# A change to a kernel

A Trainium2 kernel in raw Bass for eight cores. Each change is traced through the code before it is run; then its result is given, and at the end why.

## The inputs

The reference program's inputs, by name, type and shape, before any split over the cores:

~~~text
x: float32 [32, 256, 256]
cond_1024: float32 [32, 256]
L0_cond_router_w: float32 [8, 256]
L0_cond_router_t_w: float32 [8, 256]
L0_cond_router_bias: float32 [8]
L0_cond_sw1: float32 [512, 256]
L0_cond_sw3: float32 [512, 256]
L0_cond_sw2: float32 [256, 512]
L0_cond_rw1: float32 [8, 128, 256]
L0_cond_rw2: float32 [8, 256, 128]
L1_cond_Wx: float32 [256, 256]
L1_cond_Wh: float32 [256, 256]
L1_cond_b: float32 [256]
~~~

## The kernel

This version passes the check below. Parts that the changes do not touch are left out, as marked.

~~~python
from contextlib import ExitStack
import concourse.bass as bass
from concourse import mybir
F32 = mybir.dt.float32
F32R = mybir.dt.float32r
F16 = mybir.dt.float16
ALU = mybir.AluOpType
ACT = mybir.ActivationFunctionType
AX = mybir.AxisListType
P = 128
CORES = 8
BATCH, TIME, DIM = 32, 256, 256
SEQS = BATCH // CORES
EXPERTS = 8
HIDDEN_SHARED = 512
KT = DIM // P
STEPS = 64
CHUNKS = TIME // STEPS
TOK = STEPS * SEQS
SHARED = HIDDEN_SHARED // P
BLOCKS = SHARED + EXPERTS
TILES = 2 * SHARED + EXPERTS
EPS = 1e-9
Z_SCALE = 2.0 ** 8
COND = 0
RW = COND + KT * SEQS
RT = RW + KT * EXPERTS
RB = RT + KT * EXPERTS
RANK = RB + EXPERTS
EYE = RANK + EXPERTS
WH = EYE + P
S_COLS = WH + KT * DIM
ROUTE_TILES = [(0, TOK // P), (TOK // P, CHUNKS * TOK // P)]
LATER_TILES = ROUTE_TILES[1][1] - ROUTE_TILES[1][0]
LOGIT_CHUNKS = [(0, 1), (1, 3), (3, 4)]
LOGIT_OPS, ROUTER_OPS = 2, 25
UP_BANKS = 3
UNITS = ("T0 T1 T2 T3 T4 T5 D0 T6 T7 D1 T8 D2 T9 D3 T10 T11 D4 T12 D5 T13 D6 T14 D7 T15 "
         "D8 D9 D10 D11").split()
UNIT_COLS = KT * P
UNIT_MMS = 6
CHUNK_MMS = len(UNITS) * UNIT_MMS
WX = len(UNITS) * UNIT_COLS
W_COLS = WX + KT * DIM
EDGES = [0, 1, *range(2, W_COLS // UNIT_COLS + 1, 2)]
PIECES = [(a * UNIT_COLS, b * UNIT_COLS) for a, b in zip(EDGES, EDGES[1:])]
X_AFTER = 5
LOW_ROW = 32
BIAS_MMS = KT
INPUT_MMS = BIAS_MMS * 3 * KT
INPUT_LAG = 3
AHEAD, BEHIND = 2, 4
WARM_UPS = 9
def plan():
# ... lines 55 to 57 left out
    c = 1
    for t in range(TIME - 1):
        free = RATE + (t < MORE_STEPS)
        for n in range(1, CHUNKS):
            whole, lagged = len(blocks[n]) == CHUNK_MMS, blocks[n] and blocks[n][-1] + INPUT_LAG <= t
            if whole and len(inputs[n]) < (BIAS_MMS + INPUT_MMS if lagged else BIAS_MMS):
                inputs[n] += [t] * INPUT_RATE
                free -= INPUT_RATE
        for _ in range(free):
            if len(blocks[c]) == CHUNK_MMS and c + 1 < CHUNKS:
                c += 1
            (blocks[c] if len(blocks[c]) < CHUNK_MMS else idle).append(t)
    assert all(inputs[n][-1] <= n * STEPS - 3 for n in range(1, CHUNKS))
    return blocks, inputs, idle
RATE, INPUT_RATE = 3, 2
MORE_STEPS = 8
BLOCK_STEPS, INPUT_STEPS, IDLE_STEPS = plan()
def work_tables(c):
    pe, act, dve = {}, {}, {}
    tile_step = {}
    for mm, t in enumerate(BLOCK_STEPS[c]):
        unit, n = UNITS[mm // UNIT_MMS], mm % UNIT_MMS
        pe.setdefault(t, []).append((unit[0], int(unit[1:]), n))
        if unit[0] == "T" and n == UNIT_MMS - 1:
            tile_step[int(unit[1:])] = t
    made = []
# ... lines 84 to 103 left out
    for n, t in enumerate(INPUT_STEPS[c]):
        pe.setdefault(t, []).append(("I", n, 0))
    return pe, act, dve
PE_WORK, ACT_WORK, DVE_WORK = zip(*([{}] * 3 if c == 0 else work_tables(c) for c in range(CHUNKS)))
FIRST_PE = (
# ... lines 109 to 112 left out
FIRST_ACT = (
    "x0 w0 router w1 w2 w3 w4 squash0 copy_logits0 x1 w5 x2 squash1 scores0 high0 w6 x3 squash2 high1 "
    "copy_logits1 w7 w8 w9 squash3 copy_logits2 high2 w10 w11 high3 w12 scores1 squash4 squash5 w13 w14 "
    "squash6 bias high4 high5 squash7 w15 wh high6 high7 squash8 high8 squash9 high9 squash10 squash11 "
    "high10 high11 residual_high0 residual_high1"
).split()
FIRST_DVE = (
# ... lines 120 to 122 left out
    "first_route11 first_route12 first_route13 first_route14 half_silu3 first_route15 product3 "
    "first_route16 low2 first_route17 first_route18 later_route0 first_route19 later_route1 first_route20 "
    "low3 first_route21 first_route22 later_route2 first_route23 later_route3 first_route24 later_route4 "
    "later_route5 split_gates later_route6 later_route7 later_route8 later_route9 product4 product5 "
    "later_route10 bias low4 low5 product6 product7 low_w15 low6 low7 product8 wh later_route11 low8 "
    "product9 later_route12 later_route13 later_route14 low9 product10 later_route15 later_route16 "
    "product11 low10 later_route17 low11 later_route18 later_route19 later_route20 later_route21 "
    "later_route22 residual0 residual1 later_route23 residual_low0 later_route24 residual_low1 copy_gates"
).split()
FIRST_POOL = (
    "low_w2 low_w3 low_w5 low_w6 low_w7 low_w8 low_w9 low_w10 low_w11 low_w12 low_w13 low_w14"
).split()
def parted(step):
    what = step.rstrip("0123456789")
    return what, int(step[len(what):] or 0)
OUT_SLOTS = (4, 8)
LATE_STEPS = 8
EARLY_SLOTS = (STEPS - LATE_STEPS + 2, STEPS - LATE_STEPS + 4)
def moe_rnn(nc, x_in, w_in, s_in, b_in, scratch, out):
    with ExitStack() as ctx:
        def sb(name, shape, dt=F32):
            return ctx.enter_context(nc.sbuf_tensor(name, shape, dt))
        def pb(name, shape):
            return ctx.enter_context(nc.psum_tensor(name, shape, F32))
        def sem(name):
            return ctx.enter_context(nc.semaphore(name))
        probe = sb("probe", [P, 1])
        w_raw = sb("w_raw", [P, W_COLS])
        w_hi = sb("w_hi", [P, W_COLS], F32R)
        w_lo = sb("w_lo", [P, W_COLS], F32R)
        small = sb("small", [P, S_COLS])
        x = sb("x", [P, CHUNKS, KT, TOK])
        x_hi = sb("x_hi", [P, CHUNKS, KT, TOK], F32R)
        x_lo = sb("x_lo", [P, CHUNKS, KT, TOK], F32R)
        x1 = [sb(f"x1_{p}", [P, KT, TOK]) for p in range(2)]
        x1_hi = sb("x1_hi", [P, KT, TOK], F32R)
        x1_lo = sb("x1_lo", [P, KT, TOK], F32R)
        gate_bc = [sb(f"gate_bc{p}", [P, TOK // P, EXPERTS, P]) for p in range(2)]
        g = [sb(f"g{i}", [P, TOK]) for i in range(BLOCKS)]
        u = [sb(f"u{i}", [P, TOK]) for i in range(2)]
        hs = [sb(f"hs{i}", [P, TOK]) for i in range(4)]
        hs_hi = [sb(f"hs_hi{i}", [P, TOK], F32R) for i in range(6)]
        hs_lo = [sb(f"hs_lo{i}", [P, TOK], F32R) for i in range(6)]
        cond_t = sb("cond_t", [P, KT, P])
        cond_s = sb("cond_s", [P, KT * SEQS])
        wh_hi = sb("wh_hi", [P, KT * DIM], F16)
        wh_lo = sb("wh_lo", [P, KT * DIM], F16)
        state_parts = [sb(f"state_parts{i}", [P, KT, 2 * SEQS], F16) for i in range(4)]
        h = [sb(f"h{p}", [P, KT, TOK]) for p in range(2)]
        b_raw = sb("b_raw", [LOW_ROW + 1, DIM])
        b_parts = sb("b_parts", [P, DIM], F32R)
        ones = sb("ones", [P, TOK], F32R)
        rw_pad = sb("rw_pad", [P, KT, P], F32R)
        t_bias = sb("t_bias", [P, EXPERTS])
        route_sb = sb("route_sb", [2 * EXPERTS, CHUNKS * TOK])
        comb_t = sb("comb_t", [LATER_TILES * EXPERTS, P])
        per_token = {n: sb(n, [P, CHUNKS * TOK // P, EXPERTS])
                     for n in ("logit", "score", "sel", "hit", "first", "second", "comb")}
        per_tile = {n: sb(n, [P, CHUNKS * TOK // P]) for n in ("top", "den", "inv", "big")}
        gate_twice = sb("gate_twice", [P, TOK // P, LOW_ROW + EXPERTS])
        gate_parts = sb("gate_parts", [LOW_ROW + EXPERTS, TOK], F32R)
        pick = sb("pick", [LOW_ROW + EXPERTS, EXPERTS], F32R)
        rec = [pb(f"rec{p}", [P, 512]) for p in range(2)]
        spare = [pb(f"spare{i}", [P, 512]) for i in range(2)]
        up = [pb(f"up{i}", [P, 512]) for i in range(UP_BANKS)]
        acc = pb("acc", [P, KT, TOK])
        logit_banks = [rec[0], spare[0], rec[1]]
        turned = spare[1]
        first_gates, later_gates = rec[0], spare[0]
        spread = [bank_[:, n * TOK:(n + 1) * TOK] for bank_ in (rec[0], *spare, rec[1])
                  for n in range(2)]
        probe_set = sem("probe_set")
        small_loaded = sem("small_loaded")
        wh_loaded = sem("wh_loaded")
        b_loaded = sem("b_loaded")
        x_loaded = [sem(f"x_loaded{c}") for c in range(CHUNKS)]
        w_loaded = [sem(f"w_loaded{i}") for i in range(len(PIECES))]
        comb_stored = sem("comb_stored")
        picks_made = sem("picks_made")
        picks_cleared = sem("picks_cleared")
        gate_twice_cleared = sem("gate_twice_cleared")
        gate_hi_done = sem("gate_hi_done")
        gate_lo_done = sem("gate_lo_done")
        gate_spread = sem("gate_spread")
        gate_loaded = [sem(f"gate_loaded{c}") for c in range(CHUNKS)]
# ... lines 208 to 240 left out
        ones_set = sem("ones_set")
        b_hi_done = sem("b_hi_done")
        b_lo_done = sem("b_lo_done")
        first_high_done = sem("first_high_done")
        z_done = sem("z_done")
        h_hi_done = sem("h_hi_done")
        h_done = sem("h_done")
        h_lo_done = sem("h_lo_done")
        out_done = sem("out_done")
        block = ctx.enter_context(nc.Block())
        def z(t, m=None, steps=1):
            bank, at = rec[(t // STEPS) % 2], (t % STEPS) * SEQS
            if m is not None:
                return bank[:, m * TOK + at:m * TOK + at + steps * SEQS]
            return bank[:, 0:KT * TOK].rearrange("p (m n) -> p m n", m=KT)[:, :, at:at + SEQS]
        def state_columns(t):
            return slice((t % STEPS) * SEQS, (t % STEPS + 1) * SEQS)
        def high_part(t):
            return state_parts[(t - 1) % 4][:, :, SEQS:2 * SEQS]
        def low_part(t):
            return state_parts[t % 4][:, :, 0:SEQS]
        def up_bank(c, tile):
            return up[(c * TILES + tile) % UP_BANKS][:, 0:TOK]
        def weight_piece(col):
            return next(i for i, (a, b) in enumerate(PIECES) if a <= col < b)
        @block.sync
        def _(sp):
            sp.dma_start(x[:, 0], x_in[:, 0]).then_inc(x_loaded[0], 16)
            for n, (a, b) in enumerate(PIECES):
                sp.dma_start(w_raw[:, a:b], w_in[:, a:b]).then_inc(w_loaded[n], 16)
                if X_AFTER <= n + 1 < X_AFTER + CHUNKS - 1:
                    c = n + 2 - X_AFTER
                    sp.dma_start(x[:, c], x_in[:, c]).then_inc(x_loaded[c], 16)
            sp.dma_start(small[:, WH:], s_in[:, WH:]).then_inc(wh_loaded, 16)
            sp.wait_ge(b_cleared, 2)
            for row in (0, LOW_ROW):
                sp.dma_start(b_raw[row:row + 1, :], b_in).then_inc(b_loaded, 16)
            def gates_out():
                sp.wait_ge(comb_copied, 1)
                sp.dma_start(scratch[:, :], comb_t[:, :]).then_inc(comb_stored, 16)
                sp.wait_ge(comb_stored, 16)
            def gates_in(c):
                rows = scratch[(c - 1) * 2 * EXPERTS:c * 2 * EXPERTS, :].rearrange("(o r) n -> o (r n)", o=1)
                sp.dma_start(gate_bc[c % 2][:, :, :, :].rearrange("p s e n -> p (s e n)"),
                             rows.broadcast_to([P, EXPERTS * TOK])).then_inc(gate_loaded[c], 16)
            def store(c, k, cols):
                sp.dma_start(out[:, c, k, cols], x1[c % 2][:, k, cols]).then_inc(out_stored, 16)
            gates_out()
            gates_in(1)
            gates_in(2)
            for c in range(CHUNKS - 1):
                if 1 <= c and c + 2 < CHUNKS:
                    sp.wait_ge(hs_done, (c + 1) * BLOCKS)
                    gates_in(c + 2)
                for k in range(KT):
                    sp.wait_ge(out_done, c * KT + k + 1)
                    store(c, k, slice(0, TOK))
            late = TOK - LATE_STEPS * SEQS
            for k in range(KT):
                sp.wait_ge(out_done, (CHUNKS - 1) * KT + k + 1)
                store(CHUNKS - 1, k, slice(0, late))
            sp.wait_ge(out_done, CHUNKS * KT + 1)
            store(CHUNKS - 1, slice(0, KT), slice(late, TOK))
            sp.wait_ge(out_stored, 16 * (KT * CHUNKS + 1))
        @block.tensor
        def _(pe):
            def mm(dst, w, v, start=False, stop=False):
                return pe.matmul(dst, w, v, start=start, stop=stop, skip_group_check=True)
            def time_bias():
                pe.wait_ge(cond_tiled, 1)
                for k in range(KT):
                    ins = mm(turned[:, 0:EXPERTS], cond_t[:, k, :],
                             small[:, RT + k * EXPERTS:RT + (k + 1) * EXPERTS], k == 0, k == KT - 1)
                ins.then_inc(t_bias_done, 1)
            def logits(n):
                a, b = LOGIT_CHUNKS[n]
                pe.wait_ge(rw_lo_done, 1)
                pe.wait_ge(x_lo_done, b)
                dst = logit_banks[n][:, 0:(b - a) * TOK].rearrange("p (c n) -> p c n", c=b - a)
                for part in (x_hi, x_lo):
                    for k in range(KT):
                        ins = mm(dst, rw_pad[:, k, :], part[:, a:b, k, :], part is x_hi and k == 0,
                                 part is x_lo and k == KT - 1)
                ins.then_inc(route_done, 1)
            def turn_logits(i):
                pe.wait_ge(t_bias_copied, 1)
                if i == 0:
                    pe.wait_ge(route_copied, 1)
                else:
                    pe.wait_ge(route_copied, len(LOGIT_CHUNKS))
                    pe.wait_ge(router_step[0], LOGIT_OPS)
                for n in range(*ROUTE_TILES[i]):
                    ins = pe.transpose(turned[:, n * 2 * EXPERTS:(n + 1) * 2 * EXPERTS],
                                       route_sb[:, n * P:(n + 1) * P],
                                       small[0:2 * EXPERTS, EYE:EYE + 2 * EXPERTS])
                ins.then_inc(turned_done, 1)
# ... lines 337 to 349 left out
            def spread_gates(n):
# ... lines 351 to 359 left out
                for e in (2 * n, 2 * n + 1):
                    rows = pick[:, e:e + 1].broadcast_to([LOW_ROW + EXPERTS, P])
                    ins = mm(spread[e], rows, gate_parts[:, :], e % 2 == 0, True)
                ins.then_inc(gate_spread, 1)
            def weights_ready(col):
                pe.wait_ge(w_lo_done[weight_piece(col)], 1)
            def parts_ready(part, half, col):
                if half == 0 and part == 0:
                    pe.wait_ge(w_hi_done, weight_piece(col) + 1)
                if half == 0 and part == 2:
                    weights_ready(col)
            def up_wait(c, i):
                back, prev = divmod(c * TILES + i - UP_BANKS, TILES)
                if back >= 0:
                    if prev >= 2 * SHARED:
                        pe.wait_ge(act_done, back * BLOCKS + prev - SHARED + 1)
                    elif prev % 2:
                        pe.wait_ge(hs_done, back * BLOCKS + prev // 2 + 1)
                    else:
                        pe.wait_ge(u_done, back * SHARED + prev // 2 + 1)
            def up_mm(c, i, n):
                part, k = divmod(n, KT)
                if n == 0:
                    up_wait(c, i)
                col = UNITS.index(f"T{i}") * UNIT_COLS + k * P
                if c == 0:
                    parts_ready(part, k, col)
                    if i == 0 and k == 0 and part < 2:
                        pe.wait_ge((x_hi_done, x_lo_done)[part], 1)
                w = w_lo if part == 2 else w_hi
                v = x_lo if part == 1 else x_hi
                ins = mm(up_bank(c, i), w[:, col:col + P], v[:, c, k, :], n == 0, n == UNIT_MMS - 1)
                if n == UNIT_MMS - 1:
                    ins.then_inc(up_done, 1)
# ... lines 394 to 409 left out
            def bias_mm(c, m):
                if c == 0 and m == 0:
                    pe.wait_ge(ones_set, 1)
                    pe.wait_ge(b_lo_done, 1)
                    pe.wait_ge(hs_done, BLOCKS)
                mm(rec[c % 2][:, m * TOK:(m + 1) * TOK], b_parts[:, m * P:(m + 1) * P], ones[:, :], m == 0)
            def input_mm(c, n):
                k, part, m = n // (3 * KT), n // KT % 3, n % KT
                col = WX + k * DIM + m * P
                if part == 0 and m == 0:
                    if c == 0:
                        weights_ready(col)
                    pe.wait_ge(x1_hi_done, c * KT + k + 1)
                if part == 2 and m == 0:
                    pe.wait_ge(x1_lo_done, c * KT + k + 1)
                w = w_lo if part == 1 else w_hi
                v = x1_lo if part == 2 else x1_hi
                ins = mm(rec[c % 2][:, m * TOK:(m + 1) * TOK], w[:, col:col + P], v[:, k, :])
                if n == INPUT_MMS - 1:
                    ins.then_inc(input_done, 1)
            def moe(c, t):
                for what, i, n in PE_WORK[c].get(t, ()):
                    if what == "T":
                        up_mm(c, i, n)
                    if what == "D":
                        down_mm(c, i, n)
                    if what == "I" and i < BIAS_MMS:
                        bias_mm(c, i)
                    elif what == "I":
                        input_mm(c, i - BIAS_MMS)
            def wh(part, k, m):
                return part[:, k * DIM + m * P:k * DIM + (m + 1) * P]
            def start_state():
                pe.wait_ge(wh_loaded, 16)
                pe.wait_ge(cond_scaled, 1)
                for m in range(KT):
                    for k in range(KT):
                        mm(z(0, m), small[:, WH + k * DIM + m * P:WH + k * DIM + (m + 1) * P],
                           cond_s[:, k * SEQS:(k + 1) * SEQS])
            def weights_low(t):
                if t + 2 < TIME:
                    pe.wait_ge(h_hi_done, t + 2)
                else:
                    pe.wait_ge(h_done, t + 1)
                for m in range(KT):
                    for k in range(KT):
                        mm(z(t + 1, m), wh(wh_lo, k, m), high_part(t)[:, k, :])
            def weights_high(t):
                pe.wait_ge(h_lo_done, t + 1)
                if (t + 2) % STEPS:
                    for m in range(KT):
                        for k in range(KT):
                            ins = mm(z(t + 1, m, 2), wh(wh_hi, k, m), state_parts[t % 4][:, k, :])
                else:
                    for m in range(KT):
                        for k in range(KT):
                            ins = mm(z(t + 1, m), wh(wh_hi, k, m), low_part(t)[:, k, :])
                ins.then_inc(z_done, 1)
                if (t + 2) % STEPS == 0 and t + 2 < TIME:
                    first_high(t + 1)
            def first_high(t):
                for m in range(KT):
                    for k in range(KT):
                        ins = mm(z(t + 1, m), wh(wh_hi, k, m), high_part(t)[:, k, :])
                ins.then_inc(first_high_done, 1)
            pe.wait_ge(ones_set, 1)
            for _ in range(WARM_UPS):
                mm(acc[:, :, :], ones[:, 0:P],
                   ones[:, :].rearrange("p (o n) -> p o n", o=1).broadcast_to([P, KT, TOK]), True)
            for what, n in map(parted, FIRST_PE):
                if what == "time_bias":
# ... lines 481 to 498 left out
                    start_state()
                if what == "inputs":
                    for mm_ in range(INPUT_MMS):
                        input_mm(0, mm_)
            moe(1, -2)
            pe.wait_ge(wh_lo_done, 1)
            pe.wait_ge(h_done, 1)
            first_high(0)
            moe(1, -1)
            for t in range(TIME - 1):
                weights_low(t)
                weights_high(t)
                for c in range(1, CHUNKS):
                    moe(c, t)
                for _ in range(IDLE_STEPS.count(t)):
                    mm(spare[0][:, 0:TOK], ones[:, 0:P], ones[:, :], True)
        @block.scalar
        def _(act):
            def split_w(n):
                a, b = PIECES[n]
                act.wait_ge(w_loaded[n], 16)
                if a < WX:
                    act.copy(w_hi[:, a:b], w_raw[:, a:b]).then_inc(w_hi_done, 1)
                else:
                    act.activation(w_hi[:, a:b], w_raw[:, a:b], ACT.Copy, scale=Z_SCALE).then_inc(w_hi_done, 1)
            def split_wh():
                act.wait_ge(wh_loaded, 16)
                act.activation(wh_hi[:, :], small[:, WH:WH + KT * DIM], ACT.Copy, scale=Z_SCALE).then_inc(wh_hi_done, 1)
            def split_x(c):
                act.wait_ge(x_loaded[c], 16)
                act.copy(x_hi[:, c], x[:, c]).then_inc(x_hi_done, 1)
            def split_router():
                act.wait_ge(rw_cleared, 1)
                act.wait_ge(small_loaded, 16)
                act.copy(rw_pad[:, :, 0:EXPERTS], small[:, RW:RW + KT * EXPERTS].rearrange("p (k e) -> p k e", k=KT)
                         ).then_inc(rw_hi_done, 1)
            def split_bias():
                act.wait_ge(b_cleared, 2)
                act.wait_ge(b_loaded, 32)
                act.activation(b_parts[0:LOW_ROW + 1, :], b_raw[:, :], ACT.Copy, scale=Z_SCALE).then_inc(b_hi_done, 1)
            def copy_logits(n):
                act.wait_ge(route_done, n + 1)
                a, b = (c * TOK for c in LOGIT_CHUNKS[n])
                act.copy(route_sb[:, a:b], logit_banks[n][0:2 * EXPERTS, 0:b - a]).then_inc(route_copied, 1)
            def scores(i):
                a, b = ROUTE_TILES[i]
                act.wait_ge(router_step[i], LOGIT_OPS)
                act.activation(per_token["score"][:, a:b, :], per_token["logit"][:, a:b, :], ACT.Sigmoid
                               ).then_inc(score_done, 1)
            def squash(c, b):
                tile = 2 * b if b < SHARED else b + SHARED
                act.wait_ge(up_done, c * TILES + tile + 1)
                if c > 0:
                    act.wait_ge(hs_done, (c - 1) * BLOCKS + b + 1)
                if b < SHARED:
                    ins = act.activation(g[b][:, :], up_bank(c, tile), ACT.Tanh, scale=0.5)
                else:
                    ins = act.activation(g[b][:, :], up_bank(c, tile), ACT.Gelu)
                ins.then_inc(act_done, 1)
            def high(c, b):
                act.wait_ge(hs_done, c * BLOCKS + b + 1)
                if c * BLOCKS + b >= 6:
                    act.wait_ge(block_done, c * BLOCKS + b - 5)
                act.copy(hs_hi[b % 6][:, :], hs[b % 4][:, :]).then_inc(hs_hi_done, 1)
            def high_x1(c, k):
                act.wait_ge(x1_done, c * KT + k + 1)
                if c > 0:
                    act.wait_ge(input_done, c)
                act.copy(x1_hi[:, k, :], x1[c % 2][:, k, :]).then_inc(x1_hi_done, 1)
            def moe(c, t):
                for what, b in ACT_WORK[c].get(t, ()):
                    if what == "squash":
                        squash(c, b)
                    if what == "high":
                        high(c, b)
                    if what == "high_x1":
                        high_x1(c, b)
            def state_high(t):
                if t == 1 or t % STEPS == 0 and t > 0:
                    act.wait_ge(first_high_done, t // STEPS + 1)
                act.activation(high_part(t), z(t), ACT.Tanh, scale=1.0 / Z_SCALE).then_inc(h_hi_done, 1)
            def state(t):
                if t > 0:
                    act.wait_ge(z_done, t)
                c = t // STEPS
                if t % STEPS == 0 and c >= 2:
                    act.wait_ge(out_done, (c - 1) * KT)
                act.activation(h[c % 2][:, :, state_columns(t)], z(t), ACT.Tanh, scale=1.0 / Z_SCALE
                               ).then_inc(h_done, 1)
            act.dma_start(small[:, 0:WH], s_in[:, 0:WH]).then_inc(small_loaded, 16)
            act.wait_ge(probe_set, 1)
            act.activation(probe[:, :], probe[:, :], ACT.Sigmoid)
            for what, n in map(parted, FIRST_ACT):
                if what == "router":
                    split_router()
                if what == "x":
                    split_x(n)
                if what == "w":
                    split_w(n)
                if what == "wh":
                    split_wh()
                if what == "bias":
                    split_bias()
                if what == "copy_logits":
                    copy_logits(n)
                if what == "scores":
                    scores(n)
                if what == "squash":
                    squash(0, n)
                if what == "high":
                    high(0, n)
                if what == "residual_high":
                    high_x1(0, n)
            act.wait_ge(input_done, 1)
            state_high(0)
            state(0)
            state_high(1)
            moe(1, -1)
            for t in range(TIME - 1):
                state(t + 1)
                if t + 2 < TIME - 1:
                    state_high(t + 2)
                for c in range(1, CHUNKS):
                    moe(c, t)
        @block.gpsimd
        def _(pool):
            pool.memset(probe[:, :], 0.0).then_inc(probe_set, 1)
            pool.memset(ones[:, :].bitcast(F32), 1.0).then_inc(ones_set, 1)
            pool.memset(rw_pad[:, :, :].bitcast(F32), 0.0).then_inc(rw_cleared, 1)
            pool.memset(b_parts[:, :].bitcast(F32), 0.0).then_inc(b_cleared, 1)
            pool.memset(b_raw[:, :], 0.0).then_inc(b_cleared, 1)
            pool.memset(pick[:, :].bitcast(F32), 0.0).then_inc(picks_cleared, 1)
            pool.memset(gate_twice[:, :, :], 0.0).then_inc(gate_twice_cleared, 1)
            def low_w(n):
                a, b = PIECES[n]
                pool.wait_ge(w_hi_done, n + 1)
                pool.tensor_tensor(w_lo[:, a:b], w_raw[:, a:b], w_hi[:, a:b].bitcast(F32), ALU.subtract
                                   ).then_inc(w_lo_done[n], 1)
            pool.wait_ge(small_loaded, 16)
            pool.tensor_copy(cond_t[:, :, :].rearrange("p k (t b) -> p k t b", b=SEQS),
                             small[:, COND:COND + KT * SEQS].rearrange("p (k o b) -> p k o b", k=KT, o=1)
                             .broadcast_to([P, KT, P // SEQS, SEQS])).then_inc(cond_tiled, 1)
            for _, n in map(parted, FIRST_POOL):
                low_w(n)
        @block.vector
        def _(dve):
            def low_w(n):
                a, b = PIECES[n]
                dve.wait_ge(w_hi_done, n + 1)
                if a < WX:
                    ins = dve.tensor_tensor(w_lo[:, a:b], w_raw[:, a:b], w_hi[:, a:b].bitcast(F32), ALU.subtract)
                else:
                    ins = dve.scalar_tensor_tensor(out=w_lo[:, a:b], in0=w_raw[:, a:b], scalar=Z_SCALE,
                                                   in1=w_hi[:, a:b].bitcast(F32), op0=ALU.mult, op1=ALU.subtract)
                ins.then_inc(w_lo_done[n], 1)
            def low_wh():
                dve.wait_ge(wh_hi_done, 1)
                dve.scalar_tensor_tensor(out=wh_lo[:, :], in0=small[:, WH:WH + KT * DIM], scalar=Z_SCALE,
                                         in1=wh_hi[:, :], op0=ALU.mult, op1=ALU.subtract).then_inc(wh_lo_done, 1)
            def low_x(c):
                dve.wait_ge(x_hi_done, c + 1)
                dve.tensor_tensor(x_lo[:, c], x[:, c], x_hi[:, c].bitcast(F32), ALU.subtract).then_inc(x_lo_done, 1)
            def each(v):
                p, n = v.shape
                return v.rearrange("p (t o) -> p t o", o=1).broadcast_to([p, n, EXPERTS])
            def per_expert(v, tiles):
                return v.rearrange("p (o e) -> p o e", o=1).broadcast_to([P, tiles, EXPERTS])
            def routing(i, op):
                a, b = ROUTE_TILES[i]
                n, done = b - a, router_step[i]
                v = {k: t[:, a:b, :] for k, t in per_token.items()} | {k: t[:, a:b] for k, t in per_tile.items()}
                parts = turned[:, a * 2 * EXPERTS:b * 2 * EXPERTS].rearrange("p (t e) -> p t e", t=n)
                bias, rank = (per_expert(small[:, at:at + EXPERTS], n) for at in (RB, RANK))
                if op == 0:
                    dve.wait_ge(turned_done, i + 1)
# ... lines 674 to 677 left out
                if op == 0:
                    ins = dve.tensor_tensor(v["logit"], parts[:, :, 0:EXPERTS], per_expert(t_bias[:, :], n), ALU.add)
                elif op == 1:
                    ins = dve.tensor_tensor(v["logit"], parts[:, :, EXPERTS:], v["logit"], ALU.add)
                elif op == 2:
                    ins = dve.tensor_tensor(v["sel"], v["score"], bias, ALU.add)
                elif op in (3, 9):
                    ins = dve.tensor_reduce(v["top"], v["sel"], AX.X, ALU.max)
# ... lines 686 to 693 left out
                elif op == 8:
                    ins = dve.scalar_tensor_tensor(out=v["sel"], in0=v["first"], scalar=-3.0e38, in1=v["sel"],
                                                   op0=ALU.mult, op1=ALU.add)
                elif op == 14:
                    ins = dve.tensor_tensor(v["second"], v["first"], v["second"], ALU.add)
                elif op == 15:
                    ins = dve.tensor_tensor(v["comb"], v["second"], v["score"], ALU.mult)
                elif op == 16:
                    ins = dve.tensor_reduce(v["den"], v["comb"], AX.X, ALU.add)
                elif op == 17:
                    ins = dve.tensor_scalar(v["inv"], v["den"], EPS, None, ALU.add)
                elif op == 18:
                    ins = dve.tensor_scalar(v["big"], v["den"], EPS, None, ALU.is_gt)
# ... lines 707 to 723 left out
            def split_gates():
                dve.wait_ge(comb_turned[0], 1)
                dve.tensor_copy(gate_parts[:, :], first_gates[0:LOW_ROW + EXPERTS, 0:TOK]).then_inc(gate_hi_done, 1)
                dve.wait_ge(gate_hi_done, 1)
                low = slice(LOW_ROW, LOW_ROW + EXPERTS)
                dve.tensor_tensor(gate_parts[low, :], first_gates[low, 0:TOK], gate_parts[low, :].bitcast(F32),
                                  ALU.subtract).then_inc(gate_lo_done, 1)
            def copy_gates():
                dve.wait_ge(comb_turned[1], 1)
                dve.tensor_copy(comb_t[:, :], later_gates[0:LATER_TILES * EXPERTS, 0:P]).then_inc(comb_copied, 1)
            def low_router():
                dve.wait_ge(rw_hi_done, 1)
                dve.tensor_tensor(rw_pad[:, :, EXPERTS:2 * EXPERTS],
                                  small[:, RW:RW + KT * EXPERTS].rearrange("p (k e) -> p k e", k=KT),
                                  rw_pad[:, :, 0:EXPERTS].bitcast(F32), ALU.subtract).then_inc(rw_lo_done, 1)
            def make_picks():
                dve.wait_ge(small_loaded, 16)
                dve.wait_ge(picks_cleared, 1)
                for row in (0, LOW_ROW):
                    rows = slice(row, row + EXPERTS)
                    dve.tensor_copy(pick[rows, :], small[rows, EYE + row:EYE + row + EXPERTS]).then_inc(picks_made, 1)
            def scale_condition():
                dve.wait_ge(small_loaded, 16)
                dve.tensor_scalar(cond_s[:, :], small[:, COND:COND + KT * SEQS], Z_SCALE, None, ALU.mult
                                  ).then_inc(cond_scaled, 1)
            def copy_time_bias():
                dve.wait_ge(t_bias_done, 1)
                dve.tensor_copy(t_bias[:, :], turned[:, 0:EXPERTS]).then_inc(t_bias_copied, 1)
            def low_bias():
                dve.wait_ge(b_hi_done, 1)
                rows = slice(LOW_ROW, LOW_ROW + 1)
                dve.scalar_tensor_tensor(out=b_parts[rows, :], in0=b_raw[rows, :], scalar=Z_SCALE,
                                         in1=b_parts[rows, :].bitcast(F32), op0=ALU.mult, op1=ALU.subtract
                                         ).then_inc(b_lo_done, 1)
            def half_silu(c, j):
                dve.wait_ge(act_done, c * BLOCKS + j + 1)
                if j >= 2:
                    dve.wait_ge(hs_done, c * BLOCKS + j - 1)
                dve.scalar_tensor_tensor(out=u[j % 2][:, :], in0=g[j][:, :], scalar=1.0, in1=up_bank(c, 2 * j),
                                         op0=ALU.add, op1=ALU.mult).then_inc(u_done, 1)
            def product(c, b):
                if c * BLOCKS + b >= 4:
# ... lines 766 to 781 left out
            def low(c, b):
                dve.wait_ge(hs_hi_done, c * BLOCKS + b + 1)
                if c * BLOCKS + b >= 6:
                    dve.wait_ge(block_done, c * BLOCKS + b - 5)
                dve.tensor_tensor(hs_lo[b % 6][:, :], hs[b % 4][:, :], hs_hi[b % 6][:, :].bitcast(F32), ALU.subtract
                                  ).then_inc(hs_lo_done, 1)
            def residual(c, m):
                if m == 0:
                    dve.wait_ge(block_done, (c + 1) * BLOCKS)
                    if c >= 2:
                        dve.wait_ge(out_stored, 16 * KT * (c - 1))
                dve.scalar_tensor_tensor(out=x1[c % 2][:, m, :], in0=acc[:, m, :], scalar=1.0 / 3.0, in1=x[:, c, m, :],
                                         op0=ALU.mult, op1=ALU.add).then_inc(x1_done, 1)
            def low_x1(c, k):
                dve.wait_ge(x1_hi_done, c * KT + k + 1)
                if c > 0:
                    dve.wait_ge(input_done, c)
                dve.tensor_tensor(x1_lo[:, k, :], x1[c % 2][:, k, :], x1_hi[:, k, :].bitcast(F32), ALU.subtract
                                  ).then_inc(x1_lo_done, 1)
            def moe(c, t):
                for what, b in DVE_WORK[c].get(t, ()):
                    if what == "half_silu":
                        half_silu(c, b)
                    if what == "product":
                        product(c, b)
                    if what == "low":
                        low(c, b)
                    if what == "residual":
                        residual(c, b)
                    if what == "low_x1":
                        low_x1(c, b)
            def add_states(c, ks, a, b):
                dve.wait_ge(h_done, c * STEPS + b)
                cols = slice(a * SEQS, b * SEQS)
                dve.tensor_tensor(x1[c % 2][:, ks, cols], x1[c % 2][:, ks, cols], h[c % 2][:, ks, cols], ALU.add
                                  ).then_inc(out_done, 1)
            def state_low(t):
                dve.wait_ge(h_done, t + 1)
                dve.tensor_tensor(low_part(t), h[(t // STEPS) % 2][:, :, state_columns(t)], high_part(t),
                                  ALU.subtract).then_inc(h_lo_done, 1)
            for what, n in map(parted, FIRST_DVE):
                if what == "pick":
                    make_picks()
                if what == "cond":
                    scale_condition()
                if what == "router":
                    low_router()
                if what == "time_bias":
                    copy_time_bias()
                if what == "bias":
                    low_bias()
                if what == "wh":
                    low_wh()
                if what == "low_x":
                    low_x(n)
# ... lines 837 to 841 left out
                    split_gates()
                if what == "copy_gates":
                    copy_gates()
                if what == "half_silu":
                    half_silu(0, n)
                if what == "product":
                    product(0, n)
                if what == "low":
                    low(0, n)
                if what == "residual":
                    residual(0, n)
                if what == "residual_low":
                    low_x1(0, n)
            state_low(0)
            for t in range(TIME - 1):
                c, s = divmod(t, STEPS)
                if t + 1 < TIME - 1:
                    state_low(t + 1)
                for n in range(1, CHUNKS):
                    moe(n, t)
                if c > 0 and s in OUT_SLOTS:
                    k = OUT_SLOTS.index(s)
                    add_states(c - 1, slice(k, k + 1), 0, STEPS)
                if c == CHUNKS - 1 and s in EARLY_SLOTS:
                    k = EARLY_SLOTS.index(s)
                    add_states(c, slice(k, k + 1), 0, STEPS - LATE_STEPS)
            add_states(CHUNKS - 1, slice(0, KT), STEPS - LATE_STEPS, STEPS)
def kernel(x, cond_1024, L0_cond_router_w, L0_cond_router_t_w, L0_cond_router_bias, L0_cond_sw1,
           L0_cond_sw3, L0_cond_sw2, L0_cond_rw1, L0_cond_rw2, L1_cond_Wx, L1_cond_Wh, L1_cond_b):
    import numpy as np
    import concourse.bacc as bacc
    from concourse.bass_utils import run_bass_kernel_spmd
    def rows(a):
        a = np.asarray(a).reshape(KT, P, -1)
        return a.transpose(1, 0, 2).reshape(P, -1)
    def cols(a):
        return rows(np.asarray(a).T)
    x_np = np.asarray(x).reshape(CORES, SEQS, CHUNKS, STEPS, KT, P).transpose(0, 5, 2, 4, 3, 1)
    x_np = np.ascontiguousarray(x_np).reshape(CORES, P, CHUNKS, KT, TOK)
    w1, w3, wx = cols(L0_cond_sw1), cols(L0_cond_sw3), rows(L1_cond_Wx)
    sw2, rw1, rw2 = np.asarray(L0_cond_sw2), np.asarray(L0_cond_rw1), np.asarray(L0_cond_rw2)
    def unit(name):
        i = int(name[1:])
        if name[0] == "T" and i < 2 * SHARED:
            return (w3 if i % 2 else w1).reshape(P, KT, SHARED, P)[:, :, i // 2].reshape(P, UNIT_COLS)
        if name[0] == "T":
            return rw1[i - 2 * SHARED].reshape(P, KT, P).transpose(2, 1, 0).reshape(P, UNIT_COLS)
        if i < SHARED:
            return sw2[:, i * P:(i + 1) * P].T
        return rw2[i - SHARED].T
    w_np = np.ascontiguousarray(np.concatenate([unit(name) for name in UNITS] + [wx], axis=1))
    bias = np.broadcast_to(np.asarray(L0_cond_router_bias)[None, :], (P, EXPERTS))
    rank = np.broadcast_to(np.arange(EXPERTS, 0, -1, dtype=np.float32)[None, :], (P, EXPERTS))
    eye = np.eye(P, dtype=np.float32)
    b_np = np.asarray(L1_cond_b).reshape(1, DIM)
    maps = []
    for n in range(CORES):
        cond = np.asarray(cond_1024)[n * SEQS:(n + 1) * SEQS]
        s_np = np.concatenate([cols(cond), cols(L0_cond_router_w), cols(L0_cond_router_t_w), bias, rank, eye,
                               rows(L1_cond_Wh)], axis=1)
        maps.append({"x_in": x_np[n], "w_in": w_np, "s_in": np.ascontiguousarray(s_np), "b_in": b_np})
    nc = bacc.Bacc("TRN2", target_bir_lowering=False, num_devices=CORES)
    ins = [nc.dram_tensor(n, a.shape, F32, kind="ExternalInput").ap() for n, a in maps[0].items()]
    scratch = nc.dram_tensor("scratch", (LATER_TILES * EXPERTS, P), F32, kind="Internal").ap()
    out = nc.dram_tensor("out", (P, CHUNKS, KT, TOK), F32, kind="ExternalOutput").ap()
    moe_rnn(nc, *ins, scratch, out)
    results = run_bass_kernel_spmd(nc, maps, core_ids=list(range(CORES))).results
    got = np.stack([np.asarray(r["out"]) for r in results])
    got = got.reshape(CORES, P, CHUNKS, KT, STEPS, SEQS).transpose(0, 5, 2, 4, 3, 1)
    return np.ascontiguousarray(got).reshape(BATCH, TIME, DIM)
~~~

## The check

Each version is built for the chip and then run in the instruction-level simulator with its race detector on. The run must end, and the outputs must be finite and agree with the reference within bounds. A version can fail by a data race, a semaphore race, a deadlock, NaN or inf, wrong values, a read of memory that it has not written, or a refusal by the build. The simulator fills memory that was never written with NaN and refuses most reads of bytes that still belong to an earlier tile.

## Change 1, to the kernel above

~~~diff
--- before.py
+++ after.py
@@ -168,7 +168,6 @@
         wh_hi = sb("wh_hi", [P, KT * DIM], F16)
         wh_lo = sb("wh_lo", [P, KT * DIM], F16)
         state_parts = [sb(f"state_parts{i}", [P, KT, 2 * SEQS], F16) for i in range(4)]
-        h = [sb(f"h{p}", [P, KT, TOK]) for p in range(2)]
         b_raw = sb("b_raw", [LOW_ROW + 1, DIM])
         b_parts = sb("b_parts", [P, DIM], F32R)
         ones = sb("ones", [P, TOK], F32R)
@@ -189,6 +188,7 @@
         logit_banks = [rec[0], spare[0], rec[1]]
         turned = spare[1]
         first_gates, later_gates = rec[0], spare[0]
+        h = [bank_[:, :].rearrange("p (m n) -> p m n", m=KT) for bank_ in (spare[1], spare[0])]
         spread = [bank_[:, n * TOK:(n + 1) * TOK] for bank_ in (rec[0], *spare, rec[1])
                   for n in range(2)]
         probe_set = sem("probe_set")
@@ -511,7 +511,7 @@
                 for c in range(1, CHUNKS):
                     moe(c, t)
                 for _ in range(IDLE_STEPS.count(t)):
-                    mm(spare[0][:, 0:TOK], ones[:, 0:P], ones[:, :], True)
+                    mm(up[0][:, 0:TOK], ones[:, 0:P], ones[:, :], True)
         @block.scalar
         def _(act):
             def split_w(n):
~~~

### Trace

1. Hunks in order.
 - Hunk 1 removes the SBUF tensors `h0`, `h1`, each `[P, KT, TOK]` fp32.
 - Hunk 2 makes `h` two PSUM views: `h[0]` is bank `spare[1]`, `h[1]` is bank `spare[0]`, each 512 columns viewed as (2, 256). No semaphore changes.
 - Hunk 3 moves the idle matmul from `spare[0]` to `up[0]`, columns 0:256, start flag set.

2. Shapes and operands. TOK = 64*4 = 256, so KT*TOK = 512 fp32 is one full bank. `state` has ACT write fp32 to PSUM, a 4-byte dtype, which is legal. `state_low` reads `h` (PSUM) and `high_part` (SBUF); `add_states` reads `x1` (SBUF) and `h` (PSUM). Each has only one PSUM tensor input. GpSimd and DMA never name `h`, since stores read `x1`. SBUF use only shrinks.

3. Does an old user of `spare[1]` overlap `state(0)`? `turned` is read by `copy_time_bias` and by routing ops 0 and 1. ACT runs `act.wait_ge(input_done, 1)` before `state(0)`. That increment needs `x1_lo_done` 2 from `residual_low1`, which stands on the DVE list after the `later_route0` and `later_route1` steps. The spread banks are consumed by products before `residual0`, which waits `block_done` for all 12 blocks. The gate-transpose and spread bodies are partly left out, but PE issues them inside its FIRST_PE loop. Nothing printed remains open here.

4. Does an old user of `spare[0]` overlap `h[1]`? Its first write is `state(64)`. `copy_gates`, the last `spare[0]` reader, precedes `state_low(0)` on DVE. `h_lo_done` from there feeds `weights_high(0)` and so `z_done`, which `state` follows. By step 64 the bank is free.

5. Does the idle matmul destroy a live `up[0]` tile? The appending expression in `plan` reaches `idle` only when chunk 3 is full and there is no next chunk. The last tile, 3*16+15 = 63, has 63 % 3 = 0, so T15 is in `up[0]`. D8 to D11 follow it. D11 consumes block 11, whose product comes after `squash(3, 11)` reads T15. The wait in `down_mm` is left out, yet `input_mm` and the residual of chunk 3 also need block 11, and the matmul must use its `hs` parts. No later `up_mm` reads that bank.

6. Steady state on an `h` bank: ACT writes step t+1 while DVE reads step t? `state_low(t)` increments `h_lo_done` to t+1; `weights_high(t)` waits for t+1; its `z_done` reaches t+1; `state(t+1)` waits `z_done` t+1. At t = 0, at t = 100 and at t = 254 the read is finished before the next write begins. `state_high` writes SBUF.

7. `add_states(c - 1, ...)` at s = 4 and 8: for c = 1 it reads `h[0]` while ACT writes `h[1]`; for c = 2 it reads `h[1]` while ACT writes `h[0]`; c = 3 alternates again. The banks differ. On re-use, `state(128)` waits `out_done` (2-1)*2 = 2, after both chunk 0 reads.

8. The last chunk also has early reads: EARLY_SLOTS = (64-8+2, 64-8+4) = (58, 60). At t = 192+58 = 250, DVE runs `state_low(251)`, which waits `h_done` 252 and increments `h_lo_done` to 252. It then issues `add_states(3, slice(0, 1), 0, 56)`, reading columns 0:224 of `h[1]`, bank `spare[0]`, after `h_done` 248.

9. What holds ACT back during that read? `weights_high(251)` needs only `h_lo_done` 252, already given by `state_low(251)`. It raises `z_done` to 252, and `state(252)` writes `h[1]` columns 240:244 of both halves, the same bank and the same partitions. The c >= 2 wait on `out_done` applies only at `t % STEPS == 0`, and no other wait of ACT names this `add_states`. The same occurs at t = 252 with k = 1, against `state(254)`.

10. Columns are disjoint, 0:224 against 240:244. In SBUF that was harmless. The Trainium skill's PSUM page says ACT and DVE accesses to one bank and quadrant collide even at disjoint columns, and that the guard must be by bank. The DVE read spans hundreds of cycles against four short matmuls plus a hop, so an overlap is plausible as well as unordered.

11. The final `add_states(3, ..., 56, 64)` waits `h_done` 256, with no later ACT write.

12. Weighing: the ownership changes and the idle matmul close. The early additions of chunk 3 leave a DVE read of `spare[0]` unordered with ACT's write into that bank at steps 252 and 254. The forecast is a PSUM bank conflict, reported as a data race.

Verdict before the run: it fails with a data race (chance of passing: 22 in 100).

### Result

The version failed with a data race.

~~~text
PsumBankConflict: PSUM bank conflict (core 0): Activation WRITE(spare0) and the earlier DVE READ(spare0) both use PSUM bank 2, partitions 0-31, and nothing orders them: the earlier instruction is DVE instruction #456 and engine Activation is only synchronized with DVE instructions through #455.
Prior Instruction I-6130 : DVE TensorTensor wait:S[h_done]>=248 out=[dt.float32@x1_1_set:[[512, 128], [1, 224]]] in=[dt.float32@x1_1_set:[[512, 128], [1, 224]], dt.float32@spare0_set:[[512, 128], [1, 224]]] op=AluOpType.add  update:S[out_done]++1
Current Instruction I-5048 : ACT Activation wait:S[z_done]>=252 out=[dt.float32@spare0_set+240:[[512, 128], [256, 2], [1, 4]]] in=[dt.float32@rec1_set+240:[[512, 128], [256, 2], [1, 4]], 0, 0.00390625, 0] func=ActivationFunctionType.Tanh  update:S[h_done]++1
~~~

## Trying a fix

Step 9 found this fault: DVE #456 is `add_states` at t = 250 (`h_done` 248), and the ACT write behind `z_done` 252 is `state(252)`. ACT must wait for `out_done` 7 there and, for the twin at `state(254)`, for 8.

~~~diff
--- before.py
+++ after.py
@@ -584,4 +584,7 @@
                 if t % STEPS == 0 and c >= 2:
                     act.wait_ge(out_done, (c - 1) * KT)
+                early = t % STEPS - 2
+                if c == CHUNKS - 1 and early in EARLY_SLOTS:
+                    act.wait_ge(out_done, c * KT + EARLY_SLOTS.index(early) + 1)
                 act.activation(h[c % 2][:, :, state_columns(t)], z(t), ACT.Tanh, scale=1.0 / Z_SCALE
                                ).then_inc(h_done, 1)
~~~

Six additions precede the early pair, so counts 7 and 8 end the two reads before `state(252)` and `state(254)` write. `state_low(251)` and `state_low(253)`, ahead of them on DVE, already wait for the previous writes. No cycle arises: the additions need only `h_done` 248, and DVE waits for no later state first. The last addition follows every write. A hidden conflict over `up[0]` is the remaining risk, judged small. Chance of passing: 93 in 100.

The patched version passed the check.

The run confirms that counts 7 and 8 of `out_done` order `state(252)` and `state(254)` after the two early reads, with no deadlock; the patched version was not run on a chip. The patch cures the fault and keeps `h` in PSUM. It gives up the overlap of those two additions with the two writes. Dropping the early additions and adding chunk 3 after its last state would also do.

## Why change 1 failed

The rule comes from the message and from the Trainium skill's PSUM page: two engines on one bank and quadrant must be ordered, even at disjoint columns. Before change 1 `h` was in SBUF, where the early read and the later write touched disjoint bytes and needed no order.

On a chip (not run) an overlap would raise `PSUM_COLLISION`, mostly give the read wrong data, while by the same page a write that collides only with a read lands intact, so the harm is real.

The trace in hindsight. The forecast was right. Steps 8 and 9 decided it, and both hold; step 10 supplies the bank rule. The second pair in step 9, k = 1 at t = 252 against `state(254)`, follows from the same lines but is not named by the message; the patch orders it too, and no run tested that wait alone. Steps 3 and 5 rest partly on left-out lines (the gate transposes, `spread_gates`, `down_mm`, part of `plan`). The patched version keeps the bank choices for `h` and the idle matmul on `up[0]`, so its pass supports those closures in the simulator only.

To carry over. When a buffer moves from SBUF to PSUM, recheck each pair of engines that was safe only by disjoint columns or because both only read: within one bank and quadrant any two accesses by different engines need an order, reads against reads included, and partial early reads during a still-running producer are the place to look.
